# A change to a kernel

A Trainium2 kernel in Tile for eight cores. Each change is traced through the code before it is run; then its result is given, and at the end why.

## The inputs

From the reference program:

~~~python
kernel_name = 'mk_perceiver_d1_seqx_r4_9c0083'
~~~

The reference program's inputs, by name, type and shape, before any split over the cores:

~~~text
x: bfloat16 [2, 256, 256]
ctx_1024: bfloat16 [2, 4096, 256]
L0_xattn_w_q: bfloat16 [256, 1024]
L0_xattn_w_k: bfloat16 [256, 1024]
L0_xattn_w_v: bfloat16 [256, 1024]
L0_xattn_w_o: bfloat16 [1024, 256]
L0_attn_Wq: bfloat16 [256, 1024]
L0_attn_Wkv: bfloat16 [256, 2048]
L0_attn_Wo: bfloat16 [1024, 256]
L0_attn_pre_proj: bfloat16 [16, 16]
L0_attn_post_proj: bfloat16 [16, 16]
L0_attn_mem_k: bfloat16 [16, 16, 64]
L0_attn_mem_v: bfloat16 [16, 16, 64]
L0_ffn_w_gate: bfloat16 [768, 256]
L0_ffn_w_up: bfloat16 [768, 256]
L0_ffn_w_down: bfloat16 [256, 768]
~~~

## The kernel

This version passes the check below.

~~~python
from concourse import bass, mybir
from concourse.libnrt import (
    PhysicalAddress,
    get_dma_mask_from_physical,
    logical_to_physical_core_id,
)
BF = mybir.dt.bfloat16
F32 = mybir.dt.float32
I16 = mybir.dt.int16
U16 = mybir.dt.uint16
ALU = mybir.AluOpType
ACTF = mybir.ActivationFunctionType
AX = mybir.AxisListType
POOL = mybir.EngineType.Pool
ALL8 = [list(range(8))]
QMAX = 32767.0
SAFE = 60.0
def input_shard_spec():
    grp = ("core_b", "hbm")
    all8 = ("core_a", "core_b", "hbm")
    return {
        "x": ("core_a", None, None),
        "ctx_1024": ("core_a", "hbm", None),
        "L0_xattn_w_q": (None, grp),
        "L0_xattn_w_k": (None, grp),
        "L0_xattn_w_v": (None, grp),
        "L0_ffn_w_gate": (all8, None),
        "L0_ffn_w_up": (all8, None),
        "L0_ffn_w_down": (all8, None),
    }
def _peers(arm):
    me = arm.logical % 8
    base = arm.logical - me
    out = []
    for r in range(8):
        phys = logical_to_physical_core_id(base + r, arm.node_id_4, trn_type="TRN2")
        out.append((r, phys, PhysicalAddress.from_phys(phys)))
    return me, int(arm) % 128, out
def _engine_sets(src, peers, wanted):
    legal = {r: get_dma_mask_from_physical(src, phys) for r, phys, _ in peers if r in wanted}
    far = [r for r in wanted if legal[r] != 0xFFFF]
    near = [r for r in wanted if legal[r] == 0xFFFF]
    masks, taken = {}, 0
    if far:
        per = max(1, 8 // max(len(far), 1)) if near else 8 // len(far)
        pool = [e for e in range(16) if legal[far[0]] >> e & 1]
        for k, r in enumerate(far):
            m = sum(1 << e for e in pool[k * per : (k + 1) * per])
            masks[r] = m
            taken |= m
    if near:
        pool = [e for e in range(16) if not taken >> e & 1]
        per = len(pool) // len(near)
        for k, r in enumerate(near):
            masks[r] = sum(1 << e for e in pool[k * per : (k + 1) * per])
    return masks
def _transfer(mask, src, dst, pa, sem):
    return bass.RemoteDMATransfer(
        dma_engine_mask=mask,
        srcs=[src],
        dsts=[bass.Dst(dst, rid=pa.rid, pnc=pa.pnc, write_sem=sem)],
    )
def kernel(tc, ins, outs):
    nc = tc.nc
    out = outs[0]
    x = ins["x"]
    ctx = ins["ctx_1024"]
    V, S, T, G, SP = nc.vector, nc.scalar, nc.tensor, nc.gpsimd, nc.sync
    r_v = V.partition_id() % 4
    r_sp = SP.partition_id() % 4
    with tc.sbuf_pool(name="main", bufs=1) as mp:
        ctxn = mp.tile([128, 16, 256], BF, name="ctxn")
        cv = ctx[0].rearrange("(p c) d -> p c d", c=16)
        xt = mp.tile([128, 2, 256], BF, name="xt")
        wq = mp.tile([128, 2, 256], BF, name="wq")
        wk = mp.tile([128, 2, 256], BF, name="wk")
        wv = mp.tile([128, 2, 256], BF, name="wv")
        SP.dma_start(out=xt[:], in_=x[0].rearrange("(c p) d -> p c d", p=128))
        S.dma_start(out=ctxn[:, 0:4, :], in_=cv[:, 0:4, :])
        SP.dma_start(out=wk[:], in_=ins["L0_xattn_w_k"][:, :].rearrange("(c p) n -> p c n", p=128))
        S.dma_start(out=ctxn[:, 4:8, :], in_=cv[:, 4:8, :])
        SP.dma_start(out=wq[:], in_=ins["L0_xattn_w_q"][:, :].rearrange("(c p) n -> p c n", p=128))
        SP.dma_start(out=ctxn[:, 8:12, :], in_=cv[:, 8:12, :])
        SP.dma_start(out=ctxn[:, 12:16, :], in_=cv[:, 12:16, :])
        SP.dma_start(out=wv[:], in_=ins["L0_xattn_w_v"][:, :].rearrange("(c p) n -> p c n", p=128))
        wgu = mp.tile([96, 2, 256], BF, name="wgu")
        SP.dma_start(out=wgu[:, 0, :], in_=ins["L0_ffn_w_gate"][:, :])
        SP.dma_start(out=wgu[:, 1, :], in_=ins["L0_ffn_w_up"][:, :])
        wdn = mp.tile([32, 768], BF, name="wdn")
        SP.dma_start(out=wdn[:], in_=ins["L0_ffn_w_down"][:, :])
        idb = mp.tile([128, 128], BF, name="idb")
        G.memset(idb[:], 0.0)
        G.affine_select(out=idb[:], in_=idb[:], compare_op=ALU.not_equal, fill=1.0, base=0,
                        pattern=[[-1, 128]], channel_multiplier=1)
        mhalf = mp.tile([128, 2], F32, name="mhalf")
        G.memset(mhalf[:], -0.5)
        pid4 = mp.tile([128, 4], F32, name="pid4")
        pid1 = mp.tile([128, 1], F32, name="pid1")
        G.memset(pid4[:], 0.0)
        V.tensor_copy(pid1[:], pid4[:, bass.ds(r_v, 1)])
        warm = mp.tile([128, 2], F32, name="warm")
        S.activation(warm[:], mhalf[:], ACTF.Exp)
        VA = mp.tile([128, 32, 4, 65], BF, name="VA")
        ctxT = mp.tile([128, 4, 2, 512], BF, name="ctxT")
        ctxR = [mp.tile([128, 2, 2, 512], BF, name=f"ctxR{h}") for h in range(2)]
        def layernorm(src, dst, tag):
            p, n = src[0].shape[0], len(src)
            st = mp.tile([p, n, 6], F32, name=f"st{tag}")
            mv = mp.tile([p, n, 2], F32, name=f"mv{tag}")
            ve = mp.tile([p, n], F32, name=f"ve{tag}")
            rs = mp.tile([p, n], F32, name=f"rs{tag}")
            for k in range(n):
                V.bn_stats(out=st[:, k, :], in_=src[k])
                V.bn_aggr(out=mv[:, k, :], in_=st[:, k, :])
            V.tensor_scalar(ve[:], mv[:, :, 1], 1e-5, None, ALU.add)
            G.tensor_tensor(rs[:], ve[:], mhalf[0:p, 0:n], ALU.pow)
            def apply(k):
                V.tensor_scalar(dst[k], src[k], mv[:, k, 0:1], rs[:, k : k + 1], ALU.subtract, ALU.mult)
            return apply
        KT = mp.tile([128, 2, 4096], BF, name="KT")
        qT = mp.tile([128, 2, 256], BF, name="qT")
        xn = mp.tile([128, 2, 256], BF, name="xn")
        xnT = mp.tile([128, 2, 256], BF, name="xnT")
        on = mp.tile([128, 2, 4, 64], BF, name="on")
        oT = [mp.tile([128, 2, 128], BF, name=f"oT{t}") for t in range(2)]
        wTg = mp.tile([128, 4, 96], BF, name="wTg")
        wTd = mp.tile([128, 6, 32], BF, name="wTd")
        oT_all = [mp.tile([128, 4, 2, 128], BF, name=f"oT_all{t}") for t in range(2)]
        wt_all_gu = mp.tile([128, 4, 8, 96], BF, name="wt_all_gu")
        wt_all_d = mp.tile([128, 8, 6, 32], BF, name="wt_all_d")
        mx_all = mp.tile([4, 8], F32, name="mx_all")
        mh_all = mp.tile([1, 8], F32, name="mh_all")
        yall = mp.tile([64, 8, 256], BF, name="yall")
        sg = mp.tile([96, 2, 8], F32, name="sg")
        rg = mp.tile([96, 2, 8], F32, name="rg")
        tg = mp.tile([96, 2, 8, 32], F32, name="tg")
        qg = mp.tile([96, 2, 8, 32], I16, name="qg")
        dg = mp.tile([96, 2, 8, 32], BF, name="dg")
        sd = mp.tile([32, 24], F32, name="sd")
        rd = mp.tile([32, 24], F32, name="rd")
        td = mp.tile([32, 24, 32], F32, name="td")
        qd = mp.tile([32, 24, 32], I16, name="qd")
        dd = mp.tile([32, 24, 32], BF, name="dd")
        wgv = wgu[:].rearrange("p t (b e) -> p t b e", e=32)
        wdv0 = wdn[:].rearrange("p (b e) -> p b e", e=32)
        sgb, rgb = (t[:].unsqueeze(3).broadcast_to([96, 2, 8, 32]) for t in (sg, rg))
        sdb, rdb = (t[:].unsqueeze(2).broadcast_to([32, 24, 32]) for t in (sd, rd))
        deq = [
            lambda: V.tensor_reduce(sg[:], wgv, AX.X, ALU.max, apply_absolute_value=True),
            lambda: V.tensor_reduce(sd[:], wdv0, AX.X, ALU.max, apply_absolute_value=True),
            lambda: (V.tensor_scalar(sg[:], sg[:], 1.0 / 7.0, 1e-12, ALU.mult, ALU.max),
                     V.tensor_scalar(sd[:], sd[:], 1.0 / 7.0, 1e-12, ALU.mult, ALU.max),
                     V.reciprocal(rg[:], sg[:]), V.reciprocal(rd[:], sd[:])),
            lambda: G.tensor_tensor(tg[:], wgv, rgb, ALU.mult),
            lambda: G.tensor_tensor(td[:], wdv0, rdb, ALU.mult),
            lambda: V.tensor_scalar(qg[:], tg[:], 7.0, -8.0, ALU.min, ALU.max),
            lambda: V.tensor_scalar(qd[:], td[:], 7.0, -8.0, ALU.min, ALU.max),
            lambda: V.tensor_tensor(dg[:], qg[:], sgb, ALU.mult),
            lambda: V.tensor_tensor(dd[:], qd[:], sdb, ALU.mult),
        ]
        wo = mp.tile([128, 8, 256], BF, name="wo")
        aWq = mp.tile([128, 2, 1024], BF, name="aWq")
        aWkv = mp.tile([128, 2, 2048], BF, name="aWkv")
        aWo = mp.tile([128, 8, 256], BF, name="aWo")
        preE = mp.tile([128, 16], BF, name="preE")
        postE = mp.tile([128, 16], BF, name="postE")
        memk = mp.tile([16, 16, 64], BF, name="memk")
        memv = mp.tile([128, 16, 64], BF, name="memv")
        xown = mp.tile([64, 256], BF, name="xown")
        idf = mp.tile([128, 128], F32, name="idf")
        KT2 = mp.tile([128, 8, 272], BF, name="KT2")
        V2 = mp.tile([96, 3, 1024], BF, name="V2")
        xT2 = mp.tile([128, 2, 272], BF, name="xT2")
        Qbd = mp.tile([128, 8, 8, 4, 8], BF, name="Qbd")
        Pm = mp.tile([128, 8, 288], BF, name="Pm")
        m8 = mp.tile([128, 8], F32, name="m8")
        BDpre = mp.tile([128, 16, 8], BF, name="BDpre")
        BDpost = mp.tile([128, 16, 8], BF, name="BDpost")
        m8s = mp.tile([128, 8], F32, name="m8s")
        i4 = mp.tile([128, 8], F32, name="i4")
        c4 = mp.tile([128, 8], F32, name="c4")
        q4 = mp.tile([128, 1], F32, name="q4")
        tpos = mp.tile([128, 35], F32, name="tpos")
        cm = mp.tile([128, 35], BF, name="cm")
        cmask = mp.tile([128, 32], BF, name="cmask")
        gate = []
        late = mybir.DependencyInfo(mybir.DependencyClass.Sync, mybir.DependencyReason.DATA)
        def late_pool():
            G.memset(memv[:], 0.0)
            G.tensor_copy(idf[:], idb[:])
            G.memset(yall[:], 0.0)
            G.memset(xT2[:, :, 0:16], 0.0)
            G.memset(Qbd[:], 0.0)
            G.memset(Pm[:], 0.0)
            G.iota(i4[:], pattern=[[4, 8]], base=0, channel_multiplier=0, allow_small_or_imprecise_dtypes=True)
            G.iota(tpos[:], pattern=[[1, 35]], base=-3, channel_multiplier=0, allow_small_or_imprecise_dtypes=True)
        def late_dma(**kw):
            tc.add_manual_dep(SP.dma_start(**kw).ins, gate[3].ins.name, late, reason="behind the ctx exchange")
        def late_loads():
            late_dma(out=wo[:], in_=ins["L0_xattn_w_o"][:, :].rearrange("(c p) n -> p c n", p=128))
            late_dma(out=aWq[:], in_=ins["L0_attn_Wq"][:, :].rearrange("(c p) n -> p c n", p=128))
            late_dma(out=aWkv[:], in_=ins["L0_attn_Wkv"][:, :].rearrange("(c p) n -> p c n", p=128))
            late_dma(out=aWo[:], in_=ins["L0_attn_Wo"][:, :].rearrange("(c p) n -> p c n", p=128))
            pre, post = ins["L0_attn_pre_proj"], ins["L0_attn_post_proj"]
            for src, dst in ((pre, preE), (post, postE)):
                late_dma(out=dst[:], in_=src[:, :].unsqueeze(1).broadcast_to([16, 8, 16]))
            late_dma(out=memk[:], in_=ins["L0_attn_mem_k"][:, :, :].rearrange("h m d -> m h d"))
            late_dma(out=memv[0:16, :, :], in_=ins["L0_attn_mem_v"][:, :, :].rearrange("h m d -> m h d"))
            late_dma(
                out=xown[:],
                in_=x[0].rearrange("(i r) d -> r i d", r=4)[bass.ds(r_sp, 1), :, :].rearrange("o i d -> (o i) d"),
            )
        def late_constants():
            V.tensor_reduce(m8[:], idf[:].rearrange("p (h i) -> p i h", i=8), AX.X, ALU.add)
            V.tensor_scalar(m8s[:], m8[:], 0.125, None, ALU.mult)
            m8sb = m8s[:].unsqueeze(1).broadcast_to([128, 16, 8])
            m8b = m8[:].unsqueeze(1).broadcast_to([128, 16, 8])
            G.tensor_tensor(BDpre[:], preE[:].unsqueeze(2).broadcast_to([128, 16, 8]), m8sb, ALU.mult)
            G.tensor_tensor(BDpost[:], postE[:].unsqueeze(2).broadcast_to([128, 16, 8]), m8b, ALU.mult)
            V.tensor_tensor(c4[:], i4[:], m8[:], ALU.mult)
            V.tensor_reduce(q4[:], c4[:], AX.X, ALU.add)
        def late_constants2(bank):
            V.tensor_scalar(cm[:], tpos[:], q4[:], -1e30, ALU.is_gt, ALU.mult)
            V.tensor_copy(cmask[:], cm[:, bass.ds(3 - r_v, 32)])
            mk = bank.tile([128, 8, 16], BF, name="pj", tag="pj")
            for c in range(8):
                T.transpose(mk[:, c, :], memk[:, 2 * c : 2 * c + 2, :], idb[0:16, 0:16])
            V.tensor_copy(KT2[:, :, 0:16], mk[:])
        with (
            tc.psum_pool(name="ps_sc", bufs=2) as psc,
            tc.psum_pool(name="ps_acc", bufs=1) as pacc,
            tc.psum_pool(name="ps_pj", bufs=2) as ppj,
            tc.sbuf_pool(name="ptp", bufs=4) as ptp,
        ):
            kmx = mp.tile([128, 24], F32, name="kmx")
            kjunk = mp.tile([128, 2, 512], BF, name="kjunk")
            kbd = mp.tile([128, 2], BF, name="kbd")
            qabs = mp.tile([128, 2, 256], BF, name="qabs")
            okc = mp.tile([128, 1], F32, name="okc")
            okj = mp.tile([128, 8], F32, name="okj")
            one1 = mp.tile([128, 1], F32, name="one1")
            flag = mp.tile([1, 1], mybir.dt.int32, name="flag")
            def bound_keys():
                G.memset(kbd[:], 0.0)
                for hf in range(2):
                    sl = slice(64 * hf, 64 * hf + 64)
                    V.tensor_reduce(kbd[sl, hf : hf + 1], kmx[sl, :], AX.X, ALU.max, apply_absolute_value=True)
            def bound_check():
                bd = ppj.tile([128, 8], F32, name="pj", tag="pj")
                for q in range(2):
                    for pr in range(2):
                        o = 4 * q + 2 * pr
                        T.matmul(bd[:, o : o + 2], lhsT=qabs[:, pr, 128 * q : 128 * q + 128], rhs=kbd[:],
                                 start=True, stop=True, skip_group_check=True)
                V.tensor_scalar(okj[:], bd[:], 8.0 * SAFE, None, ALU.is_le, ALU.add, accum_out=okc[:])
            def bound_flag():
                tot = ppj.tile([1, 1], F32, name="pj", tag="pj")
                T.matmul(tot[:], lhsT=okc[:], rhs=one1[:], start=True, stop=True)
                V.tensor_scalar(flag[:], tot[:], 1023.5, None, ALU.is_lt)
            def exact_softmax():
                ks = mp.tile([128, 4096], BF, name="ks")
                vs = mp.tile([128, 32, 65], BF, name="vs")
                qs = mp.tile([128, 128], BF, name="qs")
                ax = mp.tile([128, 8, 65], F32, name="ax")
                mj = mp.tile([128, 4], F32, name="mj")
                nm = mp.tile([128, 1], F32, name="nm")
                hm = mp.tile([128, 2], F32, name="hm")
                G.memset(hm[:], 0.0)
                for hf in range(2):
                    G.memset(hm[64 * hf : 64 * hf + 64, hf : hf + 1], 1.0)
                def score_block(j):
                    sc = psc.tile([128, 1024], F32, name="sc", tag="sc")
                    for b in range(2):
                        T.matmul(sc[:, 512 * b : 512 * b + 512], lhsT=qs[:],
                                 rhs=ks[:, 1024 * j + 512 * b : 1024 * j + 512 * b + 512],
                                 start=True, stop=True, skip_group_check=True)
                    return sc
                with tc.For_i(0, 8) as i:
                    pr, pq = i // 4, i // 2
                    hf = i % 2
                    V.tensor_scalar(qs[:], qT[:].rearrange("p a (q n) -> p (a q) n", q=2)[:, bass.ds(pq, 1), :]
                                    .rearrange("p o n -> p (o n)"), hm[:, bass.ds(hf, 1)], None, ALU.mult)
                    V.tensor_copy(ks[:], KT[:, bass.ds(pr, 1), :].rearrange("p o n -> p (o n)"))
                    V.tensor_copy(vs[:], VA[:, :, bass.ds(pr * 2 + hf, 1), :].rearrange("p c o e -> p c (o e)"))
                    pa = ppj.tile([128, 65], F32, name="pj", tag="pj")
                    for j in range(4):
                        V.tensor_reduce(mj[:, j : j + 1], score_block(j)[:], AX.X, ALU.max)
                    V.tensor_reduce(nm[:], mj[:], AX.X, ALU.max)
                    V.tensor_scalar(nm[:], nm[:], -0.125, None, ALU.mult)
                    for j in range(4):
                        sc = score_block(j)
                        pe = ptp.tile([128, 1024], BF, name="pt", tag="pt")
                        S.activation(pe[:], sc[:], ACTF.Exp, bias=nm[:], scale=0.125)
                        tp = ppj.tile([128, 1024], BF, name="pj", tag="pj")
                        for c in range(8):
                            T.transpose(tp[:, 128 * c : 128 * c + 128], pe[:, 128 * c : 128 * c + 128], idb[:])
                        pt = ptp.tile([128, 1024], BF, name="pt", tag="pt")
                        V.tensor_copy(pt[:], tp[:])
                        for c in range(8):
                            T.matmul(pa[:], lhsT=pt[:, 128 * c : 128 * c + 128], rhs=vs[:, 8 * j + c, :],
                                     start=(j == 0 and c == 0), stop=(j == 3 and c == 7))
                    V.tensor_copy(ax[:, bass.ds(i, 1), :].rearrange("p o n -> p (o n)"), pa[:])
                for q in range(2):
                    for pr in range(2):
                        V.tensor_copy(acc[q][:, 2 * pr : 2 * pr + 2, :], ax[:, 4 * pr + 2 * q : 4 * pr + 2 * q + 2, :])
            def unit_src(u):
                h, o = u // 2, u % 2
                t = ctxT[:, h, :, :] if h < 4 else ctxR[(h - 4) // 2][:, h % 2, :, :]
                return lambda k, a, n: t[:, k, 256 * o + a : 256 * o + a + n]
            def k_proj(u):
                src = unit_src(u)
                kp = ppj.tile([128, 2, 256], F32, name="pj", tag="pj")
                for pr in range(2):
                    for k in range(2):
                        T.matmul(kp[:, pr, :], lhsT=wk[:, k, 128 * pr : 128 * pr + 128], rhs=src(k, 0, 256),
                                 start=k == 0, stop=k == 1)
                gate.append(V.tensor_scalar(KT[:, :, 256 * u : 256 * u + 256], kp[:], 1.0, None, ALU.mult, ALU.max,
                                            accum_out=kmx[:, u : u + 1]))
            def key_min(u):
                if u % 2:
                    V.tensor_scalar(kjunk[:], KT[:, :, 256 * u - 256 : 256 * u + 256], 1.0, None, ALU.mult, ALU.min,
                                    accum_out=kmx[:, 16 + u // 2 : 17 + u // 2])
            def v_proj(u, evac):
                src = unit_src(u)
                vp = ppj.tile([128, 2, 4, 64], F32, name="pj", tag="pj")
                for c in range(2):
                    for k in range(2):
                        T.matmul(vp[:, c, :, :], lhsT=src(k, 128 * c, 128), rhs=wv[:, k, :], start=k == 0, stop=k == 1)
                evac(VA[:, 2 * u : 2 * u + 2, :, 0:64], vp[:])
            acc = [pacc.tile([128, 4, 65], F32, name=f"acc{q}") for q in range(2)]
            pts = {}
            def scores(ch):
                sc = psc.tile([128, 2, 2, 256], F32, name="sc", tag="sc")
                for pr in range(2):
                    for hf in range(2):
                        T.matmul(sc[:, hf, pr, :],
                                 lhsT=KT[64 * hf : 64 * hf + 64, pr, 128 * ch : 128 * ch + 128],
                                 rhs=qT[64 * hf : 64 * hf + 64, pr, :], start=True, stop=True,
                                 skip_group_check=True)
                pt = ptp.tile([128, 2, 2, 256], BF, name="pt", tag="pt")
                S.activation(pt[:], sc[:], ACTF.Exp, scale=0.125)
                pts[ch] = pt
            def pv(ch, qs=(0, 1)):
                pt = pts[ch]
                for q in qs:
                    for pr in range(2):
                        for hf in range(2):
                            h = 2 * pr + hf
                            T.matmul(acc[q][:, h, :], lhsT=pt[:, hf, pr, 128 * q : 128 * q + 128], rhs=VA[:, ch, h, :],
                                     start=(ch == 0 and h == 0), stop=(ch == 31), skip_group_check=True)
            def ctx_transpose(h, tp):
                for c in range(4):
                    for k in range(2):
                        T.transpose(tp[:, k, 128 * c : 128 * c + 128],
                                    ctxn[:, 4 * h + c, 128 * k : 128 * k + 128], idb[:])
            sched = {mybir.EngineType.PE, mybir.EngineType.DVE, mybir.EngineType.Activation}
            with tc.manual_schedule(engines=sched):
                xn_apply = layernorm([xt[:, k, :] for k in range(2)], [xn[:, k, :] for k in range(2)], "x")
                tq = psc.tile([128, 2, 2, 512], BF, name="sc", tag="sc")
                ctx_transpose(0, tq[:, 0, :, :])
                S.copy(ctxT[:, 0, :, :], tq[:, 0, :, :])
                xn_apply(0)
                xn_apply(1)
                tp = ppj.tile([128, 2, 256], BF, name="pj", tag="pj")
                for t in range(2):
                    for k in range(2):
                        T.transpose(tp[:, k, 128 * t : 128 * t + 128], xn[:, t, 128 * k : 128 * k + 128], idb[:])
                V.tensor_copy(xnT[:], tp[:])
                k_proj(0)
                qp = ppj.tile([128, 2, 256], F32, name="pj", tag="pj")
                for pr in range(2):
                    for k in range(2):
                        T.matmul(qp[:, pr, :], lhsT=wq[:, k, 128 * pr : 128 * pr + 128], rhs=xnT[:, k, :],
                                 start=k == 0, stop=k == 1)
                S.copy(qT[:], qp[:])
                ctx_transpose(1, tq[:, 1, :, :])
                V.tensor_copy(ctxT[:, 1, :, :], tq[:, 1, :, :])
                k_proj(1)
            def keep_warm(dst, n):
                for _ in range(n):
                    T.matmul(dst, lhsT=idb[:, 0 : dst.shape[0]], rhs=KT[:, 0, 0:512], start=True, stop=True,
                             skip_group_check=True)
            def unit(u):
                scores(2 * u)
                if u >= 14:
                    pv(2 * u - 2)
                scores(2 * u + 1)
                if u == 15:
                    bound_flag()
                if u < 2:
                    tp = ppj.tile([128, 2, 512], BF, name="pj", tag="pj")
                    ctx_transpose(2 + u, tp[:])
                    V.tensor_copy(ctxT[:, 2 + u, :, :], tp[:])
                if u + 2 < 16:
                    k_proj(u + 2)
                if 0 < u < 14:
                    pv(2 * u - 2)
                v_proj(u, S.copy if u < 10 and u % 2 else V.tensor_copy)
                if u > 0:
                    pv(2 * u - 1)
                if u == 2:
                    late_loads()
                    S.activation(qabs[:], qT[:], ACTF.Abs)
                if u > 1 and deq:
                    deq.pop(0)()
                if u == 2:
                    key_min(1)
                if u > 0 and u + 2 < 16:
                    key_min(u + 2)
            G.memset(VA[:, :, :, 64:65], 1.0)
            with tc.manual_schedule(engines=sched):
                unit(0)
                unit(1)
            with tc.collective(replica_groups=ALL8, shared_outs=[ctxR[0][:], ctxR[1][:]], sems=2, stream="c") as cc:
                for arm in tc.SwitchCoreId([POOL], n=256):
                    me, src, peers = _peers(arm)
                    _, phys, pa = peers[me ^ 1]
                    mask = get_dma_mask_from_physical(src, phys)
                    for h in range(2):
                        cc.remote_dma_fused([
                            _transfer(mask, ctxT[:, 2 * h : 2 * h + 2, :, :], ctxR[h][:], pa, cc.sems[h].sem)])
                for h in range(2):
                    cc.wait_inc(cc.sems[h], 16, acquire=[ctxR[h][:]])
            G.memset(one1[:], 1.0)
            late_pool()
            with tc.manual_schedule(engines=sched):
                for u in range(2, 16):
                    unit(u)
                    if u == 11:
                        tp = ppj.tile([128, 576], BF, name="pj", tag="pj")
                        for t in range(2):
                            for k in range(2):
                                T.transpose(tp[:, 96 * (2 * t + k) : 96 * (2 * t + k) + 96],
                                            dg[:, t, 4 * k : 4 * k + 4, :], idb[0:96, 0:96])
                        for k in range(6):
                            T.transpose(tp[:, 384 + 32 * k : 384 + 32 * k + 32], dd[:, 4 * k : 4 * k + 4, :],
                                        idb[0:32, 0:32])
                        V.tensor_copy(wTg[:], tp[:, 0:384].rearrange("p (t e) -> p t e", e=96))
                        V.tensor_copy(wTd[:], tp[:, 384:576].rearrange("p (t e) -> p t e", e=32))
                    if u == 9:
                        late_constants()
                    if u == 10:
                        late_constants2(ppj)
                    if u == 13:
                        bound_keys()
                    if u == 14:
                        bound_check()
                for q in range(2):
                    pv(30, (q,))
                    pv(31, (q,))
            unsafe = nc.values_load(flag[0:1, 0:1], min_val=0, max_val=1)
            with tc.If(unsafe > 0):
                exact_softmax()
            with tc.manual_schedule(engines=sched):
                rden = mp.tile([128, 2, 4], F32, name="rden")
                for q in range(2):
                    V.reciprocal(rden[:, q, :], acc[q][:, :, 64])
                    V.tensor_tensor(on[:, q, :, :], acc[q][:, :, 0:64],
                                    rden[:, q, :].unsqueeze(2).broadcast_to([128, 4, 64]), ALU.mult)
                dm = psc.tile([128, 1024], F32, name="sc", tag="sc")
                keep_warm(dm[:, 0:512], 1)
                for q in range(2):
                    tp = ppj.tile([128, 2, 128], BF, name="pj", tag="pj")
                    for pr in range(2):
                        T.transpose(tp[:, pr, :], on[:, q, 2 * pr : 2 * pr + 2, :], idb[:])
                    (V.tensor_copy if q else S.copy)(oT[q][:], tp[:])
        with tc.collective(replica_groups=ALL8, shared_outs=[wt_all_gu[:], wt_all_d[:]], sems=1, stream="w") as cc:
            (rw,) = cc.sems
            inc = 0
            for arm in tc.SwitchCoreId([POOL], n=256):
                me, src, peers = _peers(arm)
                masks = _engine_sets(src, peers, range(8))
                for t in range(4):
                    cc.remote_dma_fused([
                        _transfer(masks[r], wTg[:, t, :], wt_all_gu[:, t, me, :], pa, rw.sem) for r, _, pa in peers])
                cc.remote_dma_fused([
                    _transfer(masks[r], wTd[:], wt_all_d[:, me, :, :], pa, rw.sem) for r, _, pa in peers])
            cc.wait_inc(rw, 5 * 16, acquire=[wt_all_gu[:], wt_all_d[:]])
        with tc.collective(replica_groups=ALL8, shared_outs=[oT_all[0][:], oT_all[1][:]], sems=2, stream="o") as cc:
            for arm in tc.SwitchCoreId([POOL], n=256):
                me, src, peers = _peers(arm)
                mine = [r for r in range(8) if r // 4 == me // 4]
                masks = _engine_sets(src, peers, mine)
                for t in range(2):
                    cc.remote_dma_fused([
                        _transfer(masks[r], oT[t][:], oT_all[t][:, me % 4, :, :], pa, cc.sems[t].sem)
                        for r, _, pa in peers if r in mine])
            for t in range(2):
                cc.wait_inc(cc.sems[t], 16, acquire=[oT_all[t][:]])
        with tc.psum_pool(name="ps_x2", bufs=1) as px2, tc.psum_pool(name="ps2", bufs=7) as p2:
            def bank(shape, dt=F32):
                return p2.tile(shape, dt, name="bk", tag="bk")
            oTo = mp.tile([128, 8, 64], BF, name="oTo")
            xTo = mp.tile([128, 2, 64], BF, name="xTo")
            x1n = mp.tile([128, 2, 256], BF, name="x1n")
            negm = mp.tile([128, 8], F32, name="negm")
            ssum = mp.tile([128, 8], F32, name="ssum")
            rsum = mp.tile([128, 8], F32, name="rsum")
            BDg = mp.tile([128, 8, 128], BF, name="BDg")
            AT = mp.tile([96, 3, 8, 128], BF, name="AT")
            oT2 = [mp.tile([128, 4, 64], BF, name=f"oT2{i}") for i in range(2)]
            x2p = px2.tile([64, 256], F32, name="x2p")
            def k_half(t, i, evac):
                kp = bank([128, 4, 128])
                for c4 in range(4):
                    for k in range(2):
                        c = 4 * i + c4
                        T.matmul(kp[:, c4, :], lhsT=aWkv[:, k, 128 * c : 128 * c + 128],
                                 rhs=xT2[:, k, 16 + 128 * t : 144 + 128 * t], start=k == 0, stop=k == 1)
                evac(KT2[:, 4 * i : 4 * i + 4, 16 + 128 * t : 144 + 128 * t], kp[:])
            def v_block(jc, n):
                m = (96, 96, 80)[jc]
                vp = bank([96, 512])
                if jc == 0:
                    T.matmul(vp[0:m, :], lhsT=idb[:, 0:96], rhs=memv[:, 8 * n : 8 * n + 8, :], start=True, stop=False)
                for k in range(2):
                    T.matmul(vp[0:m, :], lhsT=xT2[:, k, 96 * jc : 96 * jc + m],
                             rhs=aWkv[:, k, 1024 + 512 * n : 1024 + 512 * n + 512],
                             start=(k == 0 and jc > 0), stop=k == 1)
                return lambda evac: evac(V2[0:m, jc, 512 * n : 512 * n + 512], vp[0:m, :])
            def dots(groups):
                dp = bank([128, sum(48 + 32 * g for g in groups)])
                spans, o = [], 0
                for g in groups:
                    n = 48 + 32 * g
                    for c2 in range(2):
                        for hq in range(4):
                            c = 2 * hq + c2
                            T.matmul(dp[32 * hq : 32 * hq + 32, o : o + n], lhsT=Qbd[:, c, g, :, :],
                                     rhs=KT2[:, c, 0:n], start=c2 == 0, stop=c2 == 1, skip_group_check=True)
                    spans.append((g, o, n))
                    o += n
                ds_ = mp.tile([128, o], BF, name=f"ds{groups[0]}")
                return spans, dp, ds_
            xps = {}
            def mix(spans, ds_):
                xp = bank(ds_.shape)
                T.matmul(xp[:], lhsT=BDpre[:], rhs=ds_[:], start=True, stop=False, skip_group_check=True)
                for g, o, n in spans:
                    T.matmul(xp[:, o + n - 32 : o + n], lhsT=idb[:], rhs=cmask[:], start=False,
                             stop=True, skip_group_check=True)
                    xps[g] = xp[:, o : o + n]
            def rowmax(g):
                V.tensor_reduce(negm[:, g : g + 1], xps[g], AX.X, ALU.max, negate=True)
            def expo(g):
                S.activation(Pm[:, g, 0 : 48 + 32 * g], xps[g], ACTF.Exp, bias=negm[:, g : g + 1],
                             accum_out=ssum[:, g : g + 1])
            def rden2(g, eng):
                V.reciprocal(rsum[:, g : g + 2], ssum[:, g : g + 2])
                for k in (g + 1, g):
                    eng.tensor_scalar(BDg[:, k, :], BDpost[:].rearrange("p k i -> p (k i)"), rsum[:, k : k + 1], None,
                                      ALU.mult)
            def attn_t(j0, j1, g0, g1, evac):
                ap = bank([96, j1 - j0, g1 - g0, 128])
                for jc in range(j0, j1):
                    for g in range(g0, g1):
                        T.matmul(ap[:, jc - j0, g - g0, :], lhsT=Pm[:, g, 96 * jc : 96 * jc + 96],
                                 rhs=BDg[:, g, :], start=True, stop=True, skip_group_check=True)
                evac(AT[:, j0:j1, g0:g1, :], ap[:])
            hf32 = mp.tile([64, 1, 256], F32, name="hf32")
            wdv = wt_all_d[:].rearrange("p r c e -> p c r e")
            x2s = mp.tile([64, 256], F32, name="x2s")
            def gate_up(hT, t):
                pp = bank([128, 384])
                for c in range(6):
                    for k in range(2):
                        w = wt_all_gu[:, 2 * t + k, :, :].rearrange("p r e -> p (r e)")
                        T.matmul(pp[:, 64 * c : 64 * c + 64], lhsT=w[:, 128 * c : 128 * c + 128],
                                 rhs=hT[:, 64 * k : 64 * k + 64], start=k == 0, stop=k == 1)
                return pp
            st1 = mp.tile([128, 1], F32, name="st1")
            st4 = mp.tile([128, 4], F32, name="st4")
            hT0 = mp.tile([128, 128], BF, name="hT0")
            sg0 = mp.tile([128, 384], F32, name="sg0")
            ag = mp.tile([128, 384], F32, name="ag")
            au = mp.tile([128, 384], F32, name="au")
            sl0 = mp.tile([128, 384], F32, name="sl0")
            pr0 = mp.tile([128, 384], F32, name="pr0")
            m1 = mp.tile([1, 1], F32, name="m1")
            m4 = mp.tile([4, 1], F32, name="m4")
            gh = mp.tile([1, 1], F32, name="gh")
            gm = mp.tile([4, 1], F32, name="gm")
            sv = mp.tile([128, 5], F32, name="sv")
            iv = mp.tile([128, 5], F32, name="iv")
            s_h, s_u, s_g, s_2, s_o = (sv[:, k : k + 1] for k in range(5))
            i_h, i_u, i_g, i_2, i_o = (iv[:, k : k + 1] for k in range(5))
            hi = mp.tile([128, 128], I16, name="hi")
            hT1 = mp.tile([128, 128], BF, name="hT1")
            k4 = mp.tile([128, 2], F32, name="k4")
            gi = mp.tile([128, 384], I16, name="gi")
            sg1 = mp.tile([128, 384], F32, name="sg1")
            su = mp.tile([128, 384], U16, name="su")
            ui = mp.tile([128, 384], I16, name="ui")
            g2 = mp.tile([128, 384], I16, name="g2")
            oi = mp.tile([128, 384], I16, name="oi")
            ob = mp.tile([128, 384], BF, name="ob")
            hs = [slice(0, 192), slice(192, 384)]
            def share_max(src, dst, stream):
                with tc.collective(replica_groups=ALL8, shared_outs=[dst[:]], sems=1, stream=stream) as cc:
                    (rm,) = cc.sems
                    for arm in tc.SwitchCoreId([POOL], n=256):
                        me, src_, peers = _peers(arm)
                        masks = _engine_sets(src_, peers, range(8))
                        one = {r: m & -m for r, m in masks.items()}
                        cc.remote_dma_fused([
                            _transfer(one[r], src[:], dst[:, me : me + 1], pa, rm.sem) for r, _, pa in peers])
                    cc.wait_inc(rm, 8, acquire=[dst[:]])
            with tc.manual_schedule(engines=sched):
                x1p = [bank([128, 256]) for _ in range(2)]
                dm = bank([128, 512])
                for t in range(2):
                    T.matmul(x1p[t][:], lhsT=idb[:], rhs=xt[:, t, :], start=True, stop=False)
                T.matmul(x2p[:], lhsT=idb[0:64, 0:64], rhs=xown[:], start=True, stop=False)
                keep_warm(dm[:], 4)
                for t in range(2):
                    V.tensor_copy(oTo[:, :, 32 * t : 32 * t + 32],
                                  oT_all[t][:].rearrange("p a b (i r) -> p (a b) i r", r=4)
                                  [:, :, :, bass.ds(r_v, 1)].rearrange("p c i o -> p c (i o)"))
                apply = []
                for t in range(2):
                    for c in range(8):
                        T.matmul(x1p[t][:], lhsT=oT_all[t][:, c // 2, c % 2, :], rhs=wo[:, c, :], start=False,
                                 stop=c == 7)
                    apply.append(layernorm([x1p[t][:]], [x1n[:, t, :]], f"x1{t}"))
                apply[0](0)
                apply[1](0)
                for c in range(8):
                    T.matmul(x2p[:], lhsT=oTo[:, c, :], rhs=wo[:, c, :], start=False, stop=False)
                def x1_transpose(t):
                    tp = bank([128, 2, 128], BF)
                    for k in range(2):
                        T.transpose(tp[:, k, :], x1n[:, t, 128 * k : 128 * k + 128], idb[:])
                    S.copy(xT2[:, :, 16 + 128 * t : 144 + 128 * t], tp[:])
                def own_rows(t):
                    V.tensor_copy(xTo[:, :, 32 * t : 32 * t + 32],
                                  xT2[:, :, 16 + 128 * t : 144 + 128 * t].rearrange("p k (i r) -> p k i r", r=4)
                                  [:, :, :, bass.ds(r_v, 1)].rearrange("p k i o -> p k (i o)"))
                def queries(par):
                    qp = bank([128, 4, 8, 8])
                    for c in range(par, 8, 2):
                        for k in range(2):
                            T.matmul(qp[:, c // 2, :, :], lhsT=aWq[:, k, 128 * c : 128 * c + 128], rhs=xTo[:, k, :],
                                     start=k == 0, stop=k == 1)
                    for hf in range(2):
                        sl = slice(64 * hf, 64 * hf + 64)
                        (S.copy if par else V.tensor_copy)(Qbd[sl, par::2, :, 2 * par + hf, :], qp[sl, :, :, :])
                x1_transpose(0)
                own_rows(0)
                x1_transpose(1)
                own_rows(1)
                k_half(0, 0, V.tensor_copy)
                queries(0)
                queries(1)
                k_half(0, 1, S.copy)
                k_half(1, 0, V.tensor_copy)
                k_half(1, 1, S.copy)
                v_block(0, 0)(S.copy)
                d7 = dots((7,))
                V.tensor_copy(d7[2][:], d7[1][:])
                d6 = dots((6,))
                S.copy(d6[2][:], d6[1][:])
                d5 = dots((5, 4))
                mix(d7[0], d7[2])
                rowmax(7)
                S.copy(d5[2][:], d5[1][:])
                mix(d6[0], d6[2])
                expo(7)
                rowmax(6)
                d3 = dots((3, 2, 1, 0))
                V.tensor_copy(d3[2][:], d3[1][:])
                expo(6)
                mix(d5[0], d5[2])
                rowmax(5)
                rowmax(4)
                expo(5)
                expo(4)
                mix(d3[0], d3[2])
                for g in (3, 2, 1, 0):
                    rowmax(g)
                for g in (3, 2, 1, 0):
                    expo(g)
                v01 = v_block(0, 1)
                rden2(6, V)
                attn_t(0, 2, 6, 8, S.copy)
                rden2(4, V)
                v10 = v_block(1, 0)
                v01(V.tensor_copy)
                attn_t(2, 3, 5, 8, S.copy)
                rden2(2, V)
                attn_t(0, 2, 4, 6, S.copy)
                rden2(0, V)
                v10(V.tensor_copy)
                v20 = v_block(2, 0)
                attn_t(0, 2, 2, 4, S.copy)
                v20(V.tensor_copy)
                attn_t(0, 1, 0, 2, S.copy)
                v_block(1, 1)(V.tensor_copy)
                v_block(2, 1)(S.copy)
                for i in range(2):
                    op = bank([128, 4, 8, 8])
                    for c in range(4 * i, 4 * i + 4):
                        for jc in range(3):
                            kk = (96, 96, 80)[jc]
                            g0 = (0, 2, 5)[jc]
                            for hf in range(2):
                                h = 2 * c + hf
                                T.matmul(op[64 * hf : 64 * hf + 64, c % 4, g0:8, :],
                                         lhsT=V2[0:kk, jc, 64 * h : 64 * h + 64],
                                         rhs=AT[0:kk, jc, g0:8, 8 * h : 8 * h + 8], start=jc == 0, stop=jc == 2,
                                         skip_group_check=True)
                    (V.tensor_copy if i else S.copy)(oT2[i][:], op[:].rearrange("p c g i -> p c (g i)"))
                for c in range(8):
                    T.matmul(x2p[:], lhsT=oT2[c // 4][:, c % 4, :], rhs=aWo[:, c, :], start=False, stop=c == 7)
                S.activation(warm[:], oT2[0][:, 0, 0:2], ACTF.Sigmoid)
                layernorm([x2p[:]], [hf32[:, 0, :]], "x2")(0)
                hTp = bank([128, 128])
                keep_warm(bank([64, 512])[:], 5)
                for k in range(2):
                    T.transpose(hTp[:, 64 * k : 64 * k + 64], hf32[:, 0, 128 * k : 128 * k + 128], idf[0:64, 0:64])
                V.tensor_copy(hT0[:], hTp[:])
                V.tensor_reduce(st1[:], hTp[:], AX.X, ALU.max, apply_absolute_value=True)
                u0p = gate_up(hT0, 1)
                mp1 = bank([1, 128])
                T.transpose(mp1[:], st1[:], idf[:])
                V.tensor_reduce(m1[:], mp1[:], AX.X, ALU.max)
                g0p = gate_up(hT0, 0)
                V.tensor_reduce(st4[:, 0:1], u0p[:], AX.X, ALU.max, apply_absolute_value=True)
                S.activation(ag[:], g0p[:], ACTF.Abs)
                S.activation(sg0[:], g0p[:], ACTF.Sigmoid)
                S.activation(au[:], u0p[:], ACTF.Abs)
            share_max(m1, mh_all, "h")
            with tc.manual_schedule(engines=sched):
                V.tensor_reduce(st4[:, 1:2], ag[:], AX.X, ALU.max)
                V.tensor_reduce(gh[:], mh_all[:], AX.X, ALU.max)
                V.tensor_tensor_reduce(out=sl0[:], in0=sg0[:], in1=ag[:], scale=1.0, scalar=0.0, op0=ALU.mult,
                                       op1=ALU.max, accum_out=st4[:, 2:3])
                keep_warm(bank([128, 512])[:], 3)
                hp = bank([128, 1])
                T.matmul(hp[:], lhsT=gh[:].broadcast_to([1, 128]), rhs=one1[0:1, :], start=True, stop=True)
                V.tensor_scalar(s_h, hp[:], 1.0 / QMAX, 1e-12, ALU.mult, ALU.max)
                V.reciprocal(i_h, s_h)
                V.tensor_tensor_reduce(out=pr0[:], in0=sl0[:], in1=au[:], scale=1.0, scalar=0.0, op0=ALU.mult,
                                       op1=ALU.max, accum_out=st4[:, 3:4])
                S.activation(hi[:], hTp[:], ACTF.Copy, scale=i_h)
                S.activation(hT1[:], hi[:], ACTF.Copy, scale=s_h)
                keep_warm(bank([128, 512])[:], 3)
                mp4 = bank([4, 128])
                T.transpose(mp4[:], st4[:], idf[:])
                V.tensor_reduce(m4[:], mp4[:], AX.X, ALU.max)
                g1p = gate_up(hT1, 0)
                u1p = gate_up(hT1, 1)
                S.copy(x2s[:], x2p[:])
            share_max(m4, mx_all, "m")
            with tc.manual_schedule(engines=sched):
                V.tensor_reduce(gm[:], mx_all[:], AX.X, ALU.max)
                bp = bank([128, 4])
                T.matmul(bp[:], lhsT=gm[:].broadcast_to([4, 128]), rhs=idf[0:4, 0:4], start=True, stop=True)
                V.tensor_scalar(sv[:, 1:5], bp[:], 1.0 / QMAX, 1e-12, ALU.mult, ALU.max)
                V.reciprocal(iv[:, 1:5], sv[:, 1:5])
                for a in hs:
                    V.tensor_scalar(gi[:, a], g1p[:, a], i_g, None, ALU.mult)
                    S.activation(sg1[:, a], gi[:, a], ACTF.Sigmoid, scale=s_g)
                V.tensor_scalar(k4[:, 0:1], s_g, i_2, 1.0 / 65536.0, ALU.mult, ALU.mult)
                V.tensor_scalar(k4[:, 1:2], s_2, s_u, i_o, ALU.mult, ALU.mult)
                S.activation(ui[:], u1p[:], ACTF.Copy, scale=i_u)
                fp = bank([64, 8, 32])
                for a in hs:
                    V.tensor_scalar(su[:, a], sg1[:, a], 65536.0, None, ALU.mult)
                for a in hs:
                    V.scalar_tensor_tensor(g2[:, a], gi[:, a], k4[:, 0:1], su[:, a], ALU.mult, ALU.mult)
                for k, a in enumerate(hs):
                    V.scalar_tensor_tensor(oi[:, a], g2[:, a], k4[:, 1:2], ui[:, a], ALU.mult, ALU.mult)
                    S.copy(ob[:, a], oi[:, a])
                    if k == 0:
                        keep_warm(bank([128, 512])[:], 6)
                    for c in range(3 * k, 3 * k + 3):
                        T.matmul(fp[:], lhsT=ob[:, 64 * c : 64 * c + 64], rhs=wdv[:, c, :, :], start=c == 0,
                                 stop=c == 5)
            ysb = mp.tile([64, 256], BF, name="ysb")
            V.scalar_tensor_tensor(ysb[:], fp[:].rearrange("p r e -> p (r e)"), s_o[0:64, :], x2s[:], ALU.mult, ALU.add)
            with tc.collective(replica_groups=ALL8, shared_outs=[yall[:]], sems=1, stream="y") as cc:
                (ry,) = cc.sems
                for arm in tc.SwitchCoreId([POOL], n=256):
                    me, src, peers = _peers(arm)
                    _, phys0, pa0 = peers[0]
                    mask = get_dma_mask_from_physical(src, phys0)
                    cc.remote_dma_fused([_transfer(mask, ysb[:], yall[:, me, :], pa0, ry.sem)])
                    if me == 0:
                        cc.wait_inc(ry, 4 * 16 + 4 * 8, acquire=[yall[:]])
            SP.dma_start(out=out[:, :, :].rearrange("b (i r) d -> i b r d", r=4),
                         in_=yall[:].rearrange("i (b r) d -> i b r d", b=2))
~~~

## The check

Each version is built for the chip and then run in the instruction-level simulator with its race detector on. The run must end, and the outputs must be finite and agree with the reference within bounds. A version can fail by a data race, a semaphore race, a deadlock, NaN or inf, wrong values, a read of memory that it has not written, or a refusal by the build. The simulator fills memory that was never written with NaN and refuses most reads of bytes that still belong to an earlier tile. Tile gives a tile its slot at its first write; tiles of one tag take their slots in the order in which the code first writes them, while other ready work may be reordered; a deadlock over slots is found when the kernel is built.

## Change 1, to the kernel above

~~~diff
--- before.py
+++ after.py
@@ -426,7 +426,7 @@
             with tc.manual_schedule(engines=sched):
                 for u in range(2, 16):
                     unit(u)
-                    if u == 11:
+                    if u == 7:
                         tp = ppj.tile([128, 576], BF, name="pj", tag="pj")
                         for t in range(2):
                             for k in range(2):
~~~

### Trace

1. The diff has one hunk. `if u == 11:` becomes `if u == 7:` in the loop `for u in range(2, 16)`. The guarded body moves four iterations earlier in trace order: one `pj` tile of [128, 576] BF, four transposes of `dg`, six transposes of `dd`, and two copies into `wTg` and `wTd`. Buffers touched are `dg`, `dd`, `idb`, `wTg`, `wTd` and the PSUM tag `pj`. Shapes and indices stay as they were.

2. Space and the slot of the moved tile. [128, 576] BF is 1152 bytes per partition, under the 2 KiB bank, and `ppj` has `bufs=2` under tag `pj`. Does the moved tile break the rotation? It is written after the tile of `v_proj(7, ...)`, whose reader `evac(VA[...])` is already traced. Its own readers, the two `V.tensor_copy` lines, follow before `k_proj(10)` writes its tile in unit(8). The slot frees as before, so no cycle over slots arises here.

3. Operand legality. Transposes write BF into a BF PSUM tile from SBUF operands with `idb[0:96, 0:96]` and `idb[0:32, 0:32]`. VectorE then reads PSUM and writes SBUF. Each run of 96 or 32 elements is even and starts on a 4-byte boundary (offsets 192 and 64 bytes apart, 768 at the start of the second group), so the pairing that the Trainium skill states for 2-byte transposes under "PSUM — Partial Sum Buffer" lands each element in place. The position of the block alters none of this.

4. Who writes `dg` and `dd`, and when? The only writers are in the list `deq`: `V.tensor_tensor(dg[:], qg[:], sgb, ALU.mult)` and `V.tensor_tensor(dd[:], qd[:], sdb, ALU.mult)`. The list has nine entries: 0 is `sg`, 1 is `sd`, 2 is the scales and reciprocals, 3 is `tg`, 4 is `td`, 5 is `qg`, 6 is `qd`, 7 is `dg`, 8 is `dd`. No memset of either tile appears in the kernel, `late_pool` included.

5. Running the pops by hand. In `unit(u)` the line is `if u > 1 and deq: deq.pop(0)()`, so units 0 and 1 pop nothing. Unit 2 pops entry 0, unit 3 entry 1, unit 4 entry 2, unit 5 entry 3, unit 6 entry 4, unit 7 entry 5. Unit 8 pops entry 6, unit 9 entry 7 (`dg`), and unit 10 entry 8 (`dd`). With the old guard at 11 both were written before the block. With the new guard the block follows `unit(7)`, when the last entry executed is `qg`.

6. Could a dependency hold the transposes until units 9 and 10? Tile tracks dependencies from the history of accesses in trace order. At the block, `dg` and `dd` have no earlier write, so there is no producer to wait on; the later writes are ordered behind the reads as write-after-read, the wrong direction. PE and DVE are also in `sched` under `manual_schedule`, so both streams keep the written order. Nothing therefore closes the gap.

7. What do the reads meet? All of `dg[:, t, 4 * k : 4 * k + 4, :]` over t and k, plus all of `dd`, is unwritten at that point. A tile gets its slot at its first write, so these reads come before the tiles own any storage. In `main`, with one buffer per name, the bytes hold nothing written by this kernel under those names. If the reads were let through, the NaN fill would pass by the transposes into the `pj` tile, which the copies into `wTg` and `wTd` read ahead of the `w` exchange.

8. The remaining places. `late_constants` at 9, `late_constants2` at 10, `bound_keys` at 13 and `bound_check` at 14 touch neither `dg` nor `dd`. The `w` collective reads `wTg` and `wTd` long after either position, and `gate[3]` comes from `k_proj(3)`, so these are undisturbed.

9. Weighing. The read of `dg` and `dd` before any write is certain on every schedule, as both orders are fixed. A NaN downstream is a consequence met later. A refusal by the build over a slotless tile, or a hang, is possible, but the printed lines point first to a read of memory never written. The forecast is failure by that read.

Verdict before the run: it reads memory that it has not written, or goes out of bounds (chance of passing: 2 in 100).

### Result

The version produced NaN or inf.

~~~text
concourse.bass_interp.WorkerFailure: Worker process crashed during simulation: 2 (exit code 1), 3 (exit code 1), 4 (exit code 1), 7 (exit code 1), 8 (exit code 1)
Worker 2 raised bass_rust.NonfiniteError: pj_1164 has 49152 nan elements, 100%
(The other workers' errors are in this exception's `raised`, and on stderr.)
~~~

## Trying a fix

Step 5 found it: by the end of `unit(7)` only six `deq` entries have run. The 49152 elements are 128 x 384, the columns of `pj_1164` that the copy into `wTg` reads, all transposed from unwritten `dg`. Two pops a unit supply all nine in time.

~~~diff
--- before.py
+++ after.py
@@ -402,6 +402,7 @@
                     late_loads()
                     S.activation(qabs[:], qT[:], ACTF.Abs)
-                if u > 1 and deq:
-                    deq.pop(0)()
+                if u > 1:
+                    for _ in range(min(2, len(deq))):
+                        deq.pop(0)()
                 if u == 2:
                     key_min(1)
~~~

Units 2 to 5 pop two entries each and unit 6 the ninth, so `dg` and `dd` are written before the block behind `unit(7)`. Entry order is kept, so each input has its producer. VectorE now waits sooner on the Pool products `tg` and `td`, which need only earlier VectorE work and loaded weights, so no cycle arises. No tile or byte is added. A hidden slot or schedule fault is the small remaining risk. Chance of passing: 94 in 100.

The patched version passed the check.

The pass confirms that all nine entries now run before the moved block reads `dg` and `dd`; the patched version was not run on a chip. The patch cures the fault and keeps the block at `u == 7`. It gives up the spacing of one entry per unit, so VectorE waits on `tg` and `td` at earlier places in its order. Popping all that remain in unit 7 would, by the code, serve too.

## Why change 1 failed

The rule comes from the code and from the stated check: `dg` and `dd` have one writer each, the last two entries of `deq`, and the simulator fills memory that was never written with NaN. Before the change, `u == 11` lay behind both writes, and nothing else protected the block.

On a chip the run would be harmed too (not run): `wTg` and `wTd` are filled only here, so stale bytes would be sent as the FFN weights.

The trace in hindsight. The cause was reached, though the message is a NaN and not a refused read. Step 5 decided it, and its count holds.

Step 9 is false in "A NaN downstream is a consequence met later": the NaN is the first report, in a `pj` tile, likely inside the moved block and before the `w` exchange of step 7.

The result settles the doubts of steps 7 and 9. The build accepted the read of tiles not yet written, no hang was reported, and the simulator let the read through as NaN. Step 9's ranking rested on a guess about how the checker reports such a read. The patched version's pass agrees with step 2: the moved block's place in the `pj` rotation brought no deadlock.

To carry over. When a block that reads results of a queue popped inside a loop is moved to an earlier trip, count the pops up to the new trip and check that the entries writing its operands have already run.
